# Second-layer edge aggregation: alternating one-hot buffers and PSUM halves, one-hots built a pair ahead in the tail bodies, and the last own-row addition moved behind the tail

A Trainium2 kernel in raw Bass, reviewed for correctness before it was run.

## The reference

~~~python
import numpy as np
import jax
import jax.numpy as jnp
def _softmax(x, axis=-1):
    return jax.nn.softmax(x, axis=axis)
def _gelu(x):
    return jax.nn.gelu(x, approximate=True)
def _silu(x):
    return jax.nn.silu(x)
def _sigmoid(x):
    return jax.nn.sigmoid(x)
def _layernorm(x, axis=-1, eps=1e-05):
    m = jnp.mean(x, axis=axis, keepdims=True)
    v = jnp.var(x, axis=axis, keepdims=True)
    return (x - m) / jnp.sqrt(v + eps)
def _scatter_add(tgt, idx, src, axis=0):
    return tgt.at[idx].add(src)
def _segment_sum(src, seg, n):
    return jax.ops.segment_sum(src, seg, n)
kernel_name = 'mk_gnn_preln_d2_gnn_r8_4cfd62'
def setup_inputs(seed: int=0):
    np.random.seed(seed)
    _w = jnp.asarray
    def _rec_inputs():
        import jax
        import jax.numpy as jnp
        _gk = jax.random.key(seed)
        x = -0.0003713 + 1 * jax.random.normal(jax.random.fold_in(_gk, 1), (6250, 128), jnp.float32)
        src = jax.random.randint(jax.random.fold_in(_gk, 2), (200000,), 0, 6250, jnp.int32)
        dst = jnp.minimum((6250 * jax.random.uniform(jax.random.fold_in(_gk, 3), (200000,)) ** 2.0).astype(jnp.int32), 49999)
        _o = jnp.argsort(dst, stable=True)
        src = src[_o]
        dst = dst[_o]
        edge_attr_64 = 0.000102155 + 1.00015 * jax.random.normal(jax.random.fold_in(_gk, 11), (200000, 64), jnp.float32)
        edge_weight = jax.random.uniform(jax.random.fold_in(_gk, 13), (200000,), jnp.float32, 0.0, 0.999999)
        return (x, src, dst, edge_attr_64, edge_weight)
    x, src, dst, edge_attr_64, edge_weight = _rec_inputs()
    def _L0_gnn_setup():
        import jax, jax.numpy as jnp
        import numpy as np
        N_NODES = 12500
        N_EDGES = 62500
        IN_CH = 128
        EDGE_CH = 64
        def _glorot(key, shape):
            fan_in, fan_out = (shape[0], shape[1])
            lim = (6.0 / (fan_in + fan_out)) ** 0.5
            return jax.random.uniform(key, shape, jnp.float32, -lim, lim)
        key = jax.random.key(seed)
        ks = jax.random.split(key, 14)
        x = jax.random.normal(ks[0], (N_NODES, IN_CH), jnp.float32)
        edge_index = jax.random.randint(ks[1], (2, N_EDGES), 0, N_NODES, jnp.int64)
        edge_attr = jax.random.normal(ks[2], (N_EDGES, EDGE_CH), jnp.float32)
        timestamps = jax.random.uniform(ks[3], (N_EDGES,), jnp.float32)
        We1 = _glorot(ks[4], (EDGE_CH, 2 * EDGE_CH))
        be1 = jnp.zeros((2 * EDGE_CH,), jnp.float32)
        We2 = _glorot(ks[5], (2 * EDGE_CH, IN_CH))
        be2 = jnp.zeros((IN_CH,), jnp.float32)
        Wt = _glorot(ks[6], (1, IN_CH))
        bt = jnp.zeros((IN_CH,), jnp.float32)
        Wn1 = _glorot(ks[7], (2 * IN_CH, IN_CH))
        bn1 = jnp.zeros((IN_CH,), jnp.float32)
        Wn2 = _glorot(ks[8], (IN_CH, IN_CH))
        bn2 = jnp.zeros((IN_CH,), jnp.float32)
        return {'x': x, 'edge_index': edge_index, 'edge_attr': edge_attr, 'timestamps': timestamps, 'We1': We1, 'be1': be1, 'We2': We2, 'be2': be2, 'Wt': Wt, 'bt': bt, 'Wn1': Wn1, 'bn1': bn1, 'Wn2': Wn2, 'bn2': bn2}
    _L0_gnn_all = _L0_gnn_setup()
    _L0_gnn_in = {k: v for k, v in _L0_gnn_all.items() if k in ('We1', 'be1', 'We2', 'be2', 'Wt', 'bt', 'Wn1', 'bn1', 'Wn2', 'bn2')}
    del _L0_gnn_all
    def _L1_gnn_setup():
        import jax, jax.numpy as jnp
        import numpy as np
        N_NODES = 6250
        key = jax.random.key(seed)
        ks = jax.random.split(key, 5)
        d_in, d_out = (128, 128)
        x = jax.random.normal(ks[0], (N_NODES, d_in), dtype=jnp.float32)
        edge_index = jax.random.randint(ks[1], (2, 100000), 0, N_NODES, dtype=jnp.int64)
        W1 = jax.random.normal(ks[2], (d_in, d_out), dtype=jnp.float32) * (1.0 / np.sqrt(d_in))
        b1 = jnp.zeros((d_out,), dtype=jnp.float32)
        W2 = jax.random.normal(ks[3], (d_out, d_out), dtype=jnp.float32) * (1.0 / np.sqrt(d_out))
        b2 = jnp.zeros((d_out,), dtype=jnp.float32)
        return {'x': x, 'edge_index': edge_index, 'W1': W1, 'b1': b1, 'W2': W2, 'b2': b2}
    _L1_gnn_all = _L1_gnn_setup()
    _L1_gnn_in = {k: v for k, v in _L1_gnn_all.items() if k in ('W1', 'b1', 'W2', 'b2')}
    del _L1_gnn_all
    return {'x': x, 'src': src, 'dst': dst, 'edge_attr_64': edge_attr_64, 'edge_weight': edge_weight, 'L0_gnn_We1': _L0_gnn_in['We1'], 'L0_gnn_be1': _L0_gnn_in['be1'], 'L0_gnn_We2': _L0_gnn_in['We2'], 'L0_gnn_be2': _L0_gnn_in['be2'], 'L0_gnn_Wt': _L0_gnn_in['Wt'], 'L0_gnn_bt': _L0_gnn_in['bt'], 'L0_gnn_Wn1': _L0_gnn_in['Wn1'], 'L0_gnn_bn1': _L0_gnn_in['bn1'], 'L0_gnn_Wn2': _L0_gnn_in['Wn2'], 'L0_gnn_bn2': _L0_gnn_in['bn2'], 'L1_gnn_W1': _L1_gnn_in['W1'], 'L1_gnn_b1': _L1_gnn_in['b1'], 'L1_gnn_W2': _L1_gnn_in['W2'], 'L1_gnn_b2': _L1_gnn_in['b2']}
def reference(x, src, dst, edge_attr_64, edge_weight, L0_gnn_We1, L0_gnn_be1, L0_gnn_We2, L0_gnn_be2, L0_gnn_Wt, L0_gnn_bt, L0_gnn_Wn1, L0_gnn_bn1, L0_gnn_Wn2, L0_gnn_bn2, L1_gnn_W1, L1_gnn_b1, L1_gnn_W2, L1_gnn_b2):
    import jax
    import jax.numpy as jnp
    def _L0_gnn_ref(x, edge_index, edge_attr, timestamps, We1, be1, We2, be2, Wt, bt, Wn1, bn1, Wn2, bn2):
        import jax, jax.numpy as jnp
        import numpy as np
        N_NODES = 12500
        N_EDGES = 62500
        IN_CH = 128
        EDGE_CH = 64
        def _glorot(key, shape):
            fan_in, fan_out = (shape[0], shape[1])
            lim = (6.0 / (fan_in + fan_out)) ** 0.5
            return jax.random.uniform(key, shape, jnp.float32, -lim, lim)
        ts = timestamps[:, None]
        ef = jax.nn.relu(edge_attr @ We1 + be1) @ We2 + be2
        tw = jax.nn.sigmoid(ts @ Wt + bt)
        ef = ef * tw
        row, col = (edge_index[0], edge_index[1])
        combined = jnp.concatenate([x[row], ef], axis=1)
        msg = jax.nn.relu(combined @ Wn1 + bn1) @ Wn2 + bn2
        out = jax.ops.segment_sum(msg, col, num_segments=x.shape[0])
        return out + x
    def _L1_gnn_ref(x, edge_index, W1, b1, W2, b2):
        import jax, jax.numpy as jnp
        import numpy as np
        N_NODES = 6250
        src, dst = (edge_index[0], edge_index[1])
        agg = jax.ops.segment_sum(x[src], dst, num_segments=x.shape[0])
        h = x + agg
        h = jax.nn.relu(h @ W1 + b1)
        h = h @ W2 + b2
        return jax.nn.relu(h)
    edge_index = jnp.stack([src, dst])
    h = jnp.maximum(_layernorm(x, axis=-1), 0.0)
    x = x + _L0_gnn_ref(h, edge_index, edge_attr_64, edge_weight, L0_gnn_We1, L0_gnn_be1, L0_gnn_We2, L0_gnn_be2, L0_gnn_Wt, L0_gnn_bt, L0_gnn_Wn1, L0_gnn_bn1, L0_gnn_Wn2, L0_gnn_bn2)
    h = jnp.maximum(_layernorm(x, axis=-1), 0.0)
    x = x + _L1_gnn_ref(h, edge_index, L1_gnn_W1, L1_gnn_b1, L1_gnn_W2, L1_gnn_b2)
    return x
_drawn_inputs = setup_inputs
def setup_inputs(seed=0):
    import zlib
    import numpy as np
    out = dict(_drawn_inputs(seed))
    spreads = {'L0_gnn_be1': (0.0, 0.1),
     'L0_gnn_be2': (0.0, 0.1),
     'L0_gnn_bt': (0.0, 0.65),
     'L0_gnn_bn1': (0.0, 0.1),
     'L0_gnn_bn2': (0.0, 0.1),
     'L1_gnn_b1': (0.0, 2.0),
     'L1_gnn_b2': (0.0, 2.0)}
    factors = {'edge_weight': 45.774, 'L0_gnn_Wt': 7.198}
    for name, (base, spread) in spreads.items():
        noise = np.random.default_rng([zlib.crc32(name.encode()), seed]).standard_normal(out[name].shape)
        drawn = base * np.exp(spread * noise) if base else spread * noise
        out[name] = jnp.asarray(drawn.astype(out[name].dtype))
    for name, factor in factors.items():
        out[name] = (out[name] * factor).astype(out[name].dtype)
    return out
~~~

## The kernel before

This version passed the check below.

Parts that the change does not touch are left out, as marked.

~~~python
from contextlib import ExitStack
import concourse.bass as bass
from concourse import mybir
F32 = mybir.dt.float32
F32R = mybir.dt.float32r
BF16 = mybir.dt.bfloat16
F16 = mybir.dt.float16
I32 = mybir.dt.int32
ALU = mybir.AluOpType
ACT = mybir.ActivationFunctionType
AX = mybir.AxisListType
P = 128
D = 128
K_EDGE = 64
N_NODES = 6250
N_EDGES = 200000
EPS = 1e-5
NT = -(-N_NODES // P)
GT = 7
NG = NT // GT
N_PAD = NT * P
assert NG * GT == NT
TB = 4
BLK = TB * P
RING = 4
NPAIR = -(-N_EDGES // (2 * BLK * RING)) * RING
NBODY = NPAIR // RING
NB = 2 * NPAIR
NTILE = NB * TB
E_PAD = NTILE * P
W_LOG2 = 6
W = 1 << W_LOG2
ACC = N_PAD + W
NBP = 98
NBJ = NB // NBP
assert NBP * NBJ == NB
MAX_SWEEPS = N_PAD // W + 1
FULL_TILES = N_EDGES // P
TAIL = N_EDGES % P
EDGE_TILES = FULL_TILES + (TAIL > 0)
PAD_ROWS = 16
assert NTILE - 2 * TB < EDGE_TILES
assert TAIL in (0, 32, 64, 96)
CW = 10
TP = NT + NT % 2
CK = CW * TP
VTS = (6, 6, 4, 4)
VT1 = 4
VH = max(VTS) // 2
VH1 = VT1 // 2
CB = 12
LC = NBODY - 1
NW0 = RING * LC
NLB = NW0 // CB
NSTEP = NLB // 2
LBODY = 2 * NSTEP - 1
NWIN = NW0 + CB * NSTEP
NWG = 3
NH = NWIN // NWG
CSUM = CW * NT
C_NODES = NWIN * CW
assert NLB * CB == NW0 and 2 * NSTEP == NLB and NWG * NH == NWIN and NH <= P and CK <= 512 and LBODY + 1 < NBODY
assert len(VTS) == RING
ROUND = 1.5 * 2.0 ** 23
VISIT = 2048
MAX_VISITS = -(-NTILE // min(min(VTS), VT1))
assert all(v % 2 == 0 for v in VTS + (VT1,)) and NTILE < VISIT and VISIT * (NTILE + 1) < 2 ** 24
SLOTS = ((), (), (0, 1, 2), (3, 4, 5), (6, 7), (), (8, 9), (10, 11))
assert sum(SLOTS, ()) == tuple(range(CB))
NP3 = 3
NSLOT = 4
def gnn_program(nc, x, ea, ew, src, src_tiles, dst_tiles, dst_blocks, We1, be1, We2, be2, Wt, bt, Wn1, bn1, Wn2, bn2,
                W1, b1, W2, b2, out):
    ctx = ExitStack()
    with ctx:
        def sb(name, shape, dt=F32):
            return ctx.enter_context(nc.sbuf_tensor(name, shape, dt))
        def sem(name):
            return ctx.enter_context(nc.semaphore(name))
        def dram(name, shape, dt=F32):
            return nc.dram_tensor(name, shape, dt, kind="Internal").ap()
# ... lines 82 to 113 left out
        EC = E_PAD // P
        CROW = CB * CW
        VP = max(max(VTS), VT1)
# ... lines 117 to 128 left out
        KEYS = 2 * (NTILE + VP)
# ... lines 130 to 165 left out
        idx = sb("idx", [P, RING, 2 * TB], I32)
        RROW = RING * 2 * TB * D
        big = sb("big", [P, RROW * NP3 // 2])
        assert RROW * NP3 // 2 == RROW + 2 * 2 * TB * D
        rows = big[:, 0:RROW].rearrange("p (u q t d) -> p u q t d", u=RING, q=2, t=TB)
        msg = big[:, RROW:RROW + 2 * 2 * TB * D].rearrange("p (m q t d) -> p m q t d", m=2, q=2, t=TB)
        rows1 = big[:, :].bitcast(BF16).rearrange("p (u q t i d) -> p u q t i d", u=RING, q=2, t=TB, i=NP3)
        PARTS = NSLOT * GT * D * NP3 // 2
        parts = big[:, 0:PARTS].bitcast(BF16).rearrange("p (s t i d) -> p s t i d", s=NSLOT, t=GT, i=NP3)
        ef = sb("ef", [P, 2, BLK])
        hot = sb("hot", [P, 2, 2, TB, W], F32R)
        hot_words = hot[:, :, :, :, :].rearrange("p m q t w -> p (m q t w)")
        efs = [ef, arena[:, sum(sizes):sum(sizes) + 2 * BLK].rearrange("p (q c) -> p q c", q=2)]
        assert RING % 2 == 0
        lefts = [a[:, 0:GT * D].rearrange("p (t d) -> p t d", t=GT) for a in
                 (ef[:, :, :].rearrange("p q c -> p (q c)"), hot_words.bitcast(F32))]
        h_stages = [big[:, i * GT * D:(i + 1) * GT * D].rearrange("p (t d) -> p t d", t=GT) for i in (0, 1)]
        biases = [big[:, i * GT * D:(i + 1) * GT * D].rearrange("p (t d) -> p t d", t=GT) for i in range(4)]
        assert 4 * GT * D <= RROW
        half_at = RROW + 2 * TB * D - GT * D
        stages, stages2 = ([a[:, 0:GT * D].rearrange("p (t d) -> p t d", t=GT) for a in pair] for pair in (
            (big[:, RROW + 2 * TB * D:], big[:, half_at:]),
            (ef[:, :, :].rearrange("p q c -> p (q c)"), big[:, half_at - GT * D:])))
        assert NBJ * BLK + 2 * NB <= half_at - GT * D and PARTS <= RROW + 2 * 2 * TB * D
        dst_b = big[0:NBP, 0:NBJ * BLK].bitcast(I32).rearrange("p (j c) -> p j c", j=NBJ)
        tleast_all, tgreat_all = (nodes_flat[:, i * NTILE:(i + 1) * NTILE].bitcast(I32) for i in (0, 1))
        meets, firsts = (nodes_flat[:, i * NTILE:(i + 1) * NTILE] for i in (2, 3))
        assert 4 * NTILE <= NT * D and NTILE == EC
        hot_sum = sb("hot_sum", [P, 2, 2, W], F32R)
        cand_row, span_row = hot_words[0:1, 0:NB].bitcast(F32), hot_words[0:1, NB:2 * NB].bitcast(I32)
        hot1 = hot[:, 0, 0, :, :].rearrange("p t w -> p (t w)").bitcast(BF16).rearrange("p (q t w) -> p q t w", q=2, t=TB)
        BANK = 512
        ps = ctx.enter_context(nc.psum_tensor("ps", [P, 8 * BANK], F32))
        p_hid = [ps[:, q * BANK:(q + 1) * BANK] for q in (0, 1)]
        p_ef = [ps[:, q * BANK:(q + 1) * BANK] for q in (3, 4)]
        p_pre = [ps[:, q * BANK:(q + 1) * BANK] for q in (5, 6)]
        p_hid2, p_ef2, p_pre2 = (ps[:, q * BANK:(q + 2) * BANK] for q in (0, 3, 5))
        p_agg = ps[:, 7 * BANK:7 * BANK + 4 * W].rearrange("p (q s w) -> p q s w", q=2, s=2)
        p_iota = ps[:, 7 * BANK + 4 * W:7 * BANK + 5 * W]
        p_c = [ps[:, q * BANK:q * BANK + CK] for q in (0, 1)]
        p_c0 = ps[:, 2 * BANK:2 * BANK + CK]
        p_stored, p_own = (ps[:, q * BANK:q * BANK + CROW] for q in (2, 3))
        p_turn, p_prod = ([ps[:, q * BANK:q * BANK + GT * D].rearrange("p (t d) -> p t d", t=GT) for q in pair]
                          for pair in ((0, 4), (2, 6)))
        ident = sb("ident", [P, P])
        x_loaded = [sem(f"x_loaded{g}") for g in range(NG)]
        params_loaded = sem("params_loaded")
        dst_loaded = sem("dst_loaded")
        wn1a_loaded = sem("wn1a_loaded")
        bn1_loaded = sem("bn1_loaded")
        dst_tiles_loaded = sem("dst_tiles_loaded")
        consts_made = sem("consts_made")
        base_made = sem("base_made")
        base_stored = sem("base_stored")
        base_loaded = sem("base_loaded")
        sweeps_made = sem("sweeps_made")
        dve_chain = sem("dve_chain")
        var_made = sem("var_made")
        root_made = sem("root_made")
        stats_made = sem("stats_made")
        normed = sem("normed")
# ... lines 227 to 267 left out
        slot1_free = sem("slot1_free")
        hot1_made = sem("hot1_made")
        acc1_added = sem("acc1_added")
        tile_ends_loaded = sem("tile_ends_loaded")
        tile_up_made = sem("tile_up_made")
# ... lines 273 to 283 left out
        rows_done = sem("rows_done")
        rows_added = sem("rows_added")
        parts_first = sem("parts_first")
        left_made = sem("left_made")
# ... lines 288 to 295 left out
        N_PARAMS = 14
        block = ctx.enter_context(nc.Block())
        def load_params(engine):
            return (engine.value_load(params[0:1, 0:1], min_val=1, max_val=MAX_SWEEPS),
                    engine.value_load(params[0:1, 1:2], min_val=0, max_val=NBODY - LBODY - 1),
                    engine.value_load(params[0:1, 2:3], min_val=LBODY + 1, max_val=MAX_SWEEPS * NBODY),
                    engine.value_load(params[0:1, 3:4], min_val=LBODY + 1, max_val=NBODY))
        def body_at(start, b):
            return nc.s_assert_within(start + b, 0, NBODY - 1,
                                      skip_runtime_bounds_check_because="b ends at NBODY - start")
# ... lines 306 to 316 left out
        def _(sp):
# ... lines 318 to 324 left out
            sp.dma_start(dst_t[:, :], dst_tiles).then_inc(dst_tiles_loaded, 16)
            for to, of in ((wn1b, Wn1[D:2 * D, :]), (we2, We2), (wn2, Wn2), (w1, W1), (w2, W2)):
                sp.dma_start(to[:, :], of).then_inc(params_loaded, 16)
            for q in (0, 1):
                sp.dma_start(we1[q * K_EDGE:(q + 1) * K_EDGE, :], We1).then_inc(params_loaded, 16)
            with nc.allow_non_contiguous_dma(reason="five columns"):
                for i, b in enumerate((be1, be2, bt, b1, Wt.rearrange("a p -> (a p)"))):
                    sp.dma_start(cols[:, i:i + 1], b.rearrange("(p a) -> p a", a=1)).then_inc(params_loaded, 16)
            for to, b in ((bn2_r, bn2), (b2_r, b2)):
                sp.dma_start(to[:, :], b.rearrange("(a d) -> a d", a=1).to_broadcast([P, D])).then_inc(params_loaded, 16)
            sp.dma_start(src_i, src_tiles).then_inc(src_loaded, 16)
            ew_v = ew.rearrange("p c -> (p c)").rearrange("(n c) -> n c", c=2 * BLK)
            def load_pair(at, b, u, first):
                pair = at * RING + u
                if not first:
                    for q in (0, 1):
                        sp.wait_ge(gathered[u][q], b * (16 * TB))
                sp.dma_start(idx[:, u, :], src[bass.ds(pair, 1), :, :].rearrange("a p t -> p (a t)"))\
                  .then_inc(idx_loaded[u], 16)
                if not first:
                    sp.wait_ge(hid_mm, b * (2 * RING) + (2 * u + 2 - 2 * RING))
                sp.dma_start(ea_s[:, u, :], ea[bass.ds(pair, 1), :, :].rearrange("a p c -> p (a c)"))\
                  .then_inc(ea_loaded[u], 16)
                if not first:
                    sp.wait_ge(ef_made, b * (2 * RING) + (2 * u + 2 - 2 * RING))
                sp.dma_start(tw[:, u, :, :].rearrange("p q c -> p (q c)"), ew_v[bass.ds(pair, 1), :].to_broadcast([P, 2 * BLK]))\
# ... lines 351 to 369 left out
            sp.wait_ge(table0_stored, 16 * NG)
            for to, of in ((tleast_all, tleast_d), (tgreat_all, tgreat_d)):
                sp.dma_start(to[0:NH, :], of.rearrange("(a n) -> a n", a=1).to_broadcast([NH, NTILE]))\
                  .then_inc(tile_ends_loaded, 16)
            for b in range(1, NBODY):
                for u in range(RING):
                    load_pair(b, b, u, False)
            sp.wait_ge(sweeps_made, 1)
            sweeps, start, total, bodies = load_params(sp)
            with sp.If(sweeps > 1):
                with sp.Fori(1, sweeps) as s:
# ... lines 381 to 394 left out
            for g in range(NG):
                sp.wait_ge(parts_made, g + 1)
                sp.dma_start(t1[:, g * GT:(g + 1) * GT, :], parts[:, g % NSLOT].rearrange("p t i d -> p t (i d)"))\
                  .then_inc(table1_stored[g % NSLOT], 16)
            def load_indices(b, u, done):
                for q in (0, 1):
                    sp.wait_ge(gathered1[u][q], done * (16 * TB))
                pair = body_at(start, b) * RING + u
                sp.dma_start(idx[:, u, :], src[bass.ds(pair, 1), :, :].rearrange("a p t -> p (a t)"))\
                  .then_inc(idx1_loaded[u], 16)
            with sp.Fori(1, NSTEP) as k:
                for t in range(2 * RING):
                    b = k * 2 + (t // RING - 1)
                    load_indices(b, t % RING, b)
            with sp.Fori(LBODY, bodies) as b:
                for u in range(RING):
                    load_indices(b, u, b)
            with sp.If(sweeps > 1):
                body = sp.alloc_register("body")
                sp.reg_mov(body, bodies)
                with sp.Fori(1, sweeps) as s:
                    with sp.Fori(0, bodies) as b:
                        done = sp.snap(body, min_val=1, max_val=MAX_SWEEPS * NBODY)
                        for u in range(RING):
                            load_indices(b, u, done)
                        sp.reg_add(body, body, 1)
            ov = out.rearrange("p (t d) -> p t d", d=D)
# ... lines 422 to 426 left out
        def _(pool):
            pool.memset(ident[:, :], 0.0).then_inc(consts_made, 1)
            pool.memset(ones[:, :].bitcast(F32), 1.0).then_inc(consts_made, 1)
            pool.iota(iota_s[:, :], pattern=[[1, W]], base=0, channel_multiplier=0,
                      allow_small_or_imprecise_dtypes=True).then_inc(consts_made, 1)
            for to, pattern, base, step in ((iota_b, [[1, P]], 0, 0), (iota_k, [[1, CK]], 0, 0),
                                            (blk_up, [[1, NB]], 1, 0),
                                            (win_low, [[0, 1]], 0, CW), (win_off, [[CK, NWIN]], 0, 0)):
# ... lines 435 to 443 left out
            for g in range(NG):
                x_g = xs[:, g * GT:(g + 1) * GT, :]
                pool.wait_ge(normed, g + 1)
                pool.tensor_tensor(x_g, x_g, stages[g % 2], ALU.add).then_inc(xh_made, 1)
            def gather_block(table, to, u, q, landed, edges=TB):
                for t in range(TB):
                    n = P if t < edges else PAD_ROWS
                    at = q * TB + t
                    pool.indirect_dma_start(
                        to(u, q, t)[0:n], None, table,
                        bass.IndirectOffsetOnAxis(ap=idx[0:n, u, at:at + 1], axis=0))\
                        .then_inc(landed[u][q], 16)
            def gather_pair(table, to, u, landed):
                for q in (0, 1):
                    gather_block(table, to, u, q, landed)
            def gather_last(table, to, landed):
                for q in (0, 1):
                    gather_block(table, to, RING - 1, q, landed, EDGE_TILES - (NTILE - (2 - q) * TB))
# ... lines 462 to 523 left out
        def _(act):
# ... lines 525 to 592 left out
            act.wait_ge(sweeps_made, 1)
            sweeps, start, total, bodies = load_params(act)
            with act.If(sweeps > 1):
                with act.Fori(1, sweeps) as s:
# ... lines 597 to 617 left out
            def step(k, last):
                act.wait_ge(rows_done, k * 3 + 1)
                load_sums(act, k * (2 * CB) + CB)
                move_counts(k, sum(SLOTS[:5], ()))
                if not last:
                    act.wait_ge(rows_done, k * 3 + 2)
                    load_sums(act, k * (2 * CB) + 2 * CB)
# ... lines 625 to 629 left out
            load_sums(act, 2 * CB)
            with act.Fori(1, NSTEP - 1) as k:
                step(k, False)
            step(NSTEP - 1, True)
            act.wait_ge(acc1_added, total * (2 * RING))
            act.wait_ge(rows_added, 3 * NSTEP + 1)
            for g in (0, 1):
                act.activation(h_stages[g], acc_group(g), ACT.Copy).then_inc(h_staged, 1)
# ... lines 638 to 645 left out
        def _(pe):
# ... lines 647 to 665 left out
            pe.wait_ge(params_loaded, 16 * N_PARAMS)
            hot_f = hot[:, :, :, :, :].bitcast(F32)
            def hidden_products(b, u, n, first):
                pe.wait_ge(ea_loaded[u], b * 16 + 16)
                if not first:
                    pe.wait_ge(hid_made, n)
                for q in (0, 1):
# ... lines 673 to 675 left out
            def edge_products(n, first):
                for q in (0, 1):
                    if q == 0:
                        pe.wait_ge(hid_made, n + 2)
                    if not first and q == 0:
                        pe.wait_ge(ef_made, n)
                    i = pe.matmul(p_ef[q], we2[:, :], hid[:, q, :], start=True, stop=True)
                i.then_inc(ef_mm, 2)
            def message_products(n, m, first):
                for q in (0, 1):
                    if q == 0:
                        pe.wait_ge(ef_made, n + 2)
                        if not first:
                            pe.wait_ge(pre_made, n)
                    for t in range(TB):
# ... lines 691 to 693 left out
            def aggregate(n, m, first):
                pe.wait_ge(msg_made, n + 2)
                pe.wait_ge(hot_made, n + 2)
                if not first:
                    pe.wait_ge(acc_added, n)
                for q in (0, 1):
                    for t in range(TB):
                        pe.matmul(p_agg[:, q, 0, :], msg[:, m, q, t, :], hot_f[:, m, q, t, :],
                                  start=(t == 0), stop=(t == TB - 1))
                pe.wait_ge(hot_summed, n + 2)
                i = pe.matmul(p_agg[0:1, :, 1, :], ones[:, :], hot_sum[:, m, :, :], start=True, stop=True)
                i.then_inc(agg_mm, 1)
            seen = pe.alloc_register("seen")
            pe.reg_mov(seen, 0)
            def count_edges(win, moved, to, hots, keys, tiles, half):
                entry = pe.value_load(win_row[0:1, bass.ds(win, 1)], min_val=0, max_val=VISIT * (NTILE + 1) - 1)
                visits = nc.s_assert_within((entry // VISIT + (tiles - 1)) // tiles, 1, MAX_VISITS,
                                            skip_runtime_bounds_check_because="the entry's form")
                pe.wait_ge(c_moved, moved)
                pe.matmul(to[:, 0:2], zeros[:, 0:P], zeros[:, 0:2], start=True, stop=False, skip_group_check=True)
                with pe.Fori(0, visits):
                    used = pe.snap(seen, min_val=0, max_val=NWIN * MAX_VISITS * 2)
                    for h in (0, 1):
                        pe.wait_ge(c_hot, used + (h + 1))
                        for t in range(h * half, h * half + tiles // 2):
                            m = pe.matmul(to, hots[:, t, :], keys[:, t, :], start=False, stop=True, skip_group_check=True)
                        m.then_inc(c_hot_free, 1)
                    pe.reg_add(seen, seen, 2)
                pe.matmul(to[:, 0:2], zeros[:, 0:P], zeros[:, 0:2], start=False, stop=True, skip_group_check=True)\
                  .then_inc(c_built, 1)
            def count_early(b, u):
# ... lines 725 to 751 left out
                aggregate(s * NB + (NB - 4), 0, False)
                aggregate(s * NB + (NB - 2), 1, False)
            pe.wait_ge(nodes_made, NG)
            pe.sem_inc(c_moved, 1)
            sweep(0, True)
            pe.wait_ge(sweeps_made, 1)
            sweeps, start, total, bodies = load_params(pe)
            with pe.If(sweeps > 1):
                with pe.Fori(1, sweeps) as s:
                    sweep(s, False)
            pe.wait_ge(c_moved, NW0 + 1)
            for g in range(NG):
                pe.wait_ge(acc_staged, g + 1)
                if g >= 2:
                    pe.wait_ge(x1_made, g - 1)
                for u in range(GT):
                    i = pe.matmul(p_prod[g % 2][:, u, :], stages[g % 2][:, u, :], wn2[:, :], start=True, stop=True)
                i.then_inc(upd_mm, 1)
            pe.sem_inc(slot1_free, 2 * RING)
            for g in range(NG):
                pe.wait_ge(normed1, g + 1)
                if g >= 2:
                    pe.wait_ge(acc1_made, g - 1)
                for u in range(GT):
                    i = pe.transpose(p_turn[g % 2][:, u, :], nodes[:, g * GT + u, :], ident[:, :])
                i.then_inc(turned1, 1)
            pe.wait_ge(acc1_made, NG)
            def sum_rows(b, u):
                n = b * (2 * RING) + 2 * u
                pe.wait_ge(hot1_made, n + 2)
                for q in (0, 1):
                    pe.wait_ge(gathered1[u][q], b * (16 * TB) + 16 * TB)
                    for t in range(TB):
                        for p in range(NP3):
                            i = pe.matmul(p_agg[:, q, 0, :], rows1[:, u, q, t, p, :], hot1[:, q, t, :],
                                          start=(t == 0 and p == 0), stop=(t == TB - 1 and p == NP3 - 1))
                i.then_inc(slot1_free, 1)
            def count_late(k, i):
                count_edges(k * CB + (NW0 + i), k * CB + (NW0 + i), p_c[i % 2], hot_src1, hot_key1, VT1, VH1)
            def row_sums(to, sums):
                for a in range(NT):
                    m = pe.matmul(to, nodes[:, a, :], sums[:, :, a, :], start=(a == 0), stop=(a == NT - 1))
                m.then_inc(rows_done, 1)
            def stored_rows(l, added):
                pe.wait_ge(sums_loaded, l * 16 + 16)
                pe.wait_ge(rows_added, added)
                row_sums(p_stored, stored_sums)
            def own_rows(k, added):
                pe.wait_ge(c_moved, k * CB + (NW0 + CB + 1))
                pe.wait_ge(rows_added, added)
                row_sums(p_own, own_sums)
            pe.wait_ge(normed1, NG)
            stored_rows(0, 1)
            for u in range(RING):
                sum_rows(0, u)
                if u:
                    for i in range(4 * u - 4, 4 * u):
                        count_late(0, i)
                if u == RING - 1:
                    stored_rows(1, 2)
            with pe.Fori(1, NSTEP) as k:
                for t in range(2 * RING):
                    sum_rows(k * 2 + (t // RING - 1), t % RING)
                    if t == 0:
                        own_rows(k - 1, k * 3 - 2)
# ... lines 817 to 820 left out
                    for i in SLOTS[t]:
                        count_late(k, i)
            own_rows(NSTEP - 1, 3 * NSTEP - 2)
            with pe.Fori(LBODY, total) as b:
                for u in range(RING):
                    sum_rows(b, u)
            pe.wait_ge(acc1_added, total * (2 * RING))
            pe.wait_ge(rows_added, 3 * NSTEP + 1)
            for g in range(NG + 1):
                if g < NG:
# ... lines 831 to 846 left out
        def _(dve):
# ... lines 848 to 906 left out
            def first_windows():
# ... lines 908 to 916 left out
                settle()
            def next_windows(done, n):
                dve.tensor_scalar(rel[:, :], rel[:, :], float(W), None, ALU.subtract).then_inc(done, 1)
                dve.tensor_scalar(base_now[:, :], base_now[:, :], W, N_PAD, ALU.add, ALU.min).then_inc(done, 1)
                dve.wait_ge(done, n * 2 + 2)
                dve.sem_inc(windows_moved, 1)
            iota_t, iota1_t = (p_iota.rearrange("p (a w) -> p a w", a=1).to_broadcast([P, n, W]) for n in (2 * TB, TB))
            def one_hot(to, iota, b, u, q):
                at = b * (RING * 2 * TB) + (2 * u + q) * TB
                r = rel[:, bass.ds(at, TB)].rearrange("p (t a) -> p t a", a=1).to_broadcast([P, TB, W])
                return dve.tensor_tensor(to[:, q, :, :], iota, r, ALU.is_equal)
            dve.wait_ge(base_loaded, 32)
            dve.wait_ge(consts_made, 10)
# ... lines 930 to 942 left out
            settle()
            chain(dve.tensor_scalar(params[:, 1:2], params[:, 1:2], NBODY - LBODY - 1, None, ALU.min))
            settle()
            chain(dve.tensor_scalar(params[:, 3:4], params[:, 1:2], -1, NBODY, ALU.mult, ALU.add))
# ... lines 947 to 949 left out
            dve.wait_ge(sweeps_made, 1)
            sweeps, start, total, bodies = load_params(dve)
            dve.wait_ge(dst_tiles_loaded, 16)
            first_windows()
            dve.wait_ge(acc_zeroed, 1)
            chain(dve.memset(p_agg, 0.0))
            def window_base(blk):
                return dve.value_load(base_now[0:1, bass.ds(blk, 1)], min_val=0, max_val=N_PAD)
            def add_sums(total, blk, pairs):
                starts = [window_base(blk + q) for q in (0, 1)]
                dve.wait_ge(agg_mm, pairs)
                for q, at in enumerate(starts):
                    to = acc[:, :, bass.ds(at, W)]
                    dve.wait_ge(acc_added, total + q)
                    dve.tensor_tensor(to, p_agg[:, q, :, :], to, ALU.add).then_inc(acc_added, 1)
            def messages(n, s, b, u):
                dve.wait_ge(pre_mm, n + 2)
# ... lines 967 to 970 left out
            def pair_hots0(b, u):
                at = b * (RING * 2 * TB) + 2 * u * TB
                r = rel[:, bass.ds(at, 2 * TB)].rearrange("p (t a) -> p t a", a=1).to_broadcast([P, 2 * TB, W])
                dve.tensor_tensor(hot[:, u % 2, :, :, :].rearrange("p q t w -> p (q t) w"), iota_t, r, ALU.is_equal)\
                   .then_inc(hot_made, 2)
            def sum_hots(n, m):
                dve.wait_ge(hot_made, n + 2)
                with nc.allow_low_precision("sums of four zeros and ones"):
                    dve.tensor_reduce(hot_sum[:, m, :, :], hot[:, m, :, :, :].rearrange("p q t w -> p q w t"), AX.X, ALU.add)\
                       .then_inc(hot_summed, 2)
            def weigh(n, u):
# ... lines 982 to 1073 left out
            def sweep(s, counted):
                for u in range(RING):
                    pair_step(s, 0, u, u)
                    if counted and u < NWG:
                        window_entries(u)
                    if counted and u == NWG:
                        edge_keys()
                        dve.wait_ge(win_loaded, 16)
# ... lines 1082 to 1120 left out
                for t in range(g * GT, (g + 1) * GT):
                    i = dve.bn_stats(stats[:, t, :], xs[:, t, :])
                i.then_inc(x1_stats, 1)
            dve.wait_ge(x1_stats, NG)
            layer_norm_scales(2)
            first_windows()
            for g in range(NG + 1):
                if g == 1:
                    dve.wait_ge(parts_second, 1)
                    dve.tensor_tensor(parts[:, 0, :, 2, :], lefts[0], parts[:, 0, :, 1, :], ALU.subtract).then_inc(parts_made, 1)
                if g < NG:
                    dve.wait_ge(parts_first, g + 1)
                    if g >= 2:
                        dve.wait_ge(parts_made, g - 1)
                    dve.tensor_tensor(lefts[g % 2], nodes[:, g * GT:(g + 1) * GT, :], parts[:, g % NSLOT, :, 0, :],
                                      ALU.subtract).then_inc(left_made, 1)
                m = g - 1
                if m >= 1:
                    dve.wait_ge(parts_second, m + 1)
                    dve.tensor_tensor(parts[:, m % NSLOT, :, 2, :], lefts[m % 2], parts[:, m % NSLOT, :, 1, :],
                                      ALU.subtract).then_inc(parts_made, 1)
            for g in range(NG):
                dve.wait_ge(turned1, g + 1)
                dve.tensor_copy(acc_group(g), p_turn[g % 2]).then_inc(acc1_made, 1)
            chain(dve.tensor_scalar(dense_edges, dst_t[:, :], float(C_NODES), -float(2 * N_PAD), ALU.is_lt, ALU.mult))
            settle()
            chain(dve.tensor_tensor(rel[:, :], rel[:, :], dense_edges, ALU.add))
            chain(dve.tensor_copy(p_iota, iota_s[:, :]))
            settle()
            dve.wait_ge(acc1_made, NG)
            def add_sums1(starts, added, total, pairs):
                dve.wait_ge(rows_added, added)
                dve.wait_ge(slot1_free, pairs + 2 * RING)
                for q, at in enumerate(starts):
                    to = acc[:, 0, bass.ds(at, W)]
                    dve.wait_ge(acc1_added, total + q)
                    dve.tensor_tensor(to, p_agg[:, q, 0, :], to, ALU.add).then_inc(acc1_added, 1)
            def pair_hots(b, u):
                for q in (0, 1):
                    one_hot(hot1, iota1_t, b, u, q).then_inc(hot1_made, 1)
            def pair_bases(b, u):
                return [window_base(b * (2 * RING) + 2 * u + q) for q in (0, 1)]
            def pair_sums(starts, n, u, added):
                add_sums1(starts, added, n * (2 * RING) + 2 * u, n * RING + u + 1)
            dve.wait_ge(keys_moved, 1)
            for i in (0, 1):
                dve.wait_ge(c_stored[i], 16 + 16 * (NW0 // 2))
            dve.sem_inc(rows_added, 1)
            def add_rows(p_rows, done, at, blocks):
                dve.wait_ge(rows_done, done + 1)
                dve.wait_ge(acc1_added, blocks)
                to = acc[:, 0, bass.ds(at, CROW)]
                dve.tensor_tensor(to, p_rows, to, ALU.add).then_inc(rows_added, 1)
            def add_stored(l, done, blocks):
                add_rows(p_stored, done, l * CROW, blocks)
            def add_own(k, done, blocks):
                add_rows(p_own, done, k * CROW + NLB * CROW, blocks)
            def slot(k, b, u, windows, added):
                at = body_at(start, b)
                pair_hots(at, u)
                starts = pair_bases(at, u)
                for i in windows:
                    window_hots(window_entry(k * CB + (NW0 + i), VT1), hot_src1, hot_key1, src_b1, key1, VT1, VH1)
                pair_sums(starts, b, u, added)
            for u in range(RING):
                slot(0, 0, u, range(4 * u - 4, 4 * u) if u else (), 1 if u < 2 else 2)
                if u == 1:
                    add_stored(0, 0, 4)
            with dve.Fori(1, NSTEP) as k:
                for t in range(2 * RING):
                    b = k * 2 + (t // RING - 1)
                    slot(k, b, t % RING, SLOTS[t], k * 3 + (-1, 0, 1, 1, 2, 2, 2, 2)[t])
                    blocks = b * (2 * RING) + (2 * (t % RING) + 2)
                    if t == 0:
                        add_stored(k * 2 - 1, k * 3 - 2, blocks)
                    if t == 1:
                        add_own(k - 1, k * 3 - 1, blocks)
                    if t == 3:
                        add_stored(k * 2, k * 3, blocks)
            add_stored(NLB - 1, 3 * NSTEP - 2, LBODY * 2 * RING)
            dve.wait_ge(rows_added, 3 * NSTEP)
            add_own(NSTEP - 1, 3 * NSTEP - 1, LBODY * 2 * RING)
            with dve.Fori(LBODY, bodies) as b:
                for u in range(RING):
                    pair_hots(body_at(start, b), u)
                    pair_sums(pair_bases(body_at(start, b), u), b, u, 3 * NSTEP + 1)
            with dve.If(sweeps > 1):
                body = dve.alloc_register("body")
                dve.reg_mov(body, bodies)
                with dve.Fori(1, sweeps) as s:
                    done = dve.snap(body, min_val=0, max_val=MAX_SWEEPS * NBODY)
                    dve.wait_ge(acc1_added, done * (2 * RING))
                    next_windows(rel1_made, s - 1)
                    with dve.Fori(0, bodies) as b:
                        done = dve.snap(body, min_val=0, max_val=MAX_SWEEPS * NBODY)
                        for u in range(RING):
                            pair_hots(body_at(start, b), u)
                            pair_sums(pair_bases(body_at(start, b), u), done, u, 3 * NSTEP + 1)
                        dve.reg_add(body, body, 1)
            b2_g = b2_r[:, :].rearrange("p (a d) -> p a d", a=1).to_broadcast([P, GT, D])
            for g in range(NG):
                x_g, y = xs[:, g * GT:(g + 1) * GT, :], stages2[g % 2]
                dve.wait_ge(out_mm, g + 1)
                dve.tensor_tensor(y, p_prod[g % 2], b2_g, ALU.add).then_inc(out_chain, 1)
                dve.wait_ge(out_chain, g + 1)
                dve.scalar_tensor_tensor(out=x_g, in0=y, scalar=0.0, in1=x_g, op0=ALU.max, op1=ALU.add)\
                   .then_inc(out_made, 1)
def kernel(x, src, dst, edge_attr_64, edge_weight, **w):
    import numpy as np
    import concourse.bacc as bacc
    from concourse.bass_utils import run_bass_kernel_spmd
    x, src, dst, ea, ew = (np.asarray(a) for a in (x, src, dst, edge_attr_64, edge_weight))
    extra = E_PAD - N_EDGES
    src = np.pad(src, (0, extra))
    dst = np.pad(dst, (0, extra), mode="edge")
    ea = np.pad(ea, ((0, extra), (0, 0)))
    arrays = {
        "x": np.pad(x, ((0, N_PAD - N_NODES), (0, 0))).reshape(P, NT * D),
        "ea": ea.reshape(NPAIR, 2, BLK, K_EDGE).transpose(0, 1, 3, 2).reshape(NPAIR, P, BLK),
        "ew": np.pad(ew, (0, extra)).reshape(P, E_PAD // P),
        "src": src.reshape(NPAIR, 2 * TB, P).transpose(0, 2, 1),
        "src_tiles": src.reshape(NTILE, P).T,
        "dst_tiles": dst.reshape(NTILE, P).T,
        "dst_blocks": dst.reshape(NBP, NBJ, BLK),
    }
    names = {"We1": "L0_gnn_We1", "be1": "L0_gnn_be1", "We2": "L0_gnn_We2", "be2": "L0_gnn_be2", "Wt": "L0_gnn_Wt",
             "bt": "L0_gnn_bt", "Wn1": "L0_gnn_Wn1", "bn1": "L0_gnn_bn1", "Wn2": "L0_gnn_Wn2", "bn2": "L0_gnn_bn2",
             "W1": "L1_gnn_W1", "b1": "L1_gnn_b1", "W2": "L1_gnn_W2", "b2": "L1_gnn_b2"}
# ... lines 1249 to 1252 left out
    args = {k: nc.dram_tensor(f"in_{k}", a.shape, mybir.dt.from_np(a.dtype), kind="ExternalInput").ap()
            for k, a in arrays.items()}
    out = nc.dram_tensor("out", (P, NT * D), F32, kind="ExternalOutput").ap()
# ... lines 1256 to 1259 left out
~~~

## The change

The second layer's gathered-row sums used one one-hot buffer and one PSUM slice, so VectorE and TensorE took turns on every pair of blocks. The change gives even and odd pairs their own one-hot buffer (`hot1s`) and their own half of `p_agg`. In the tail bodies VectorE then builds the next pair's one-hots before it adds the current pair's sums. The last `add_own` moves after the tail loop, so the tail need not wait for that product.

~~~diff
--- before.py
+++ after.py
@@ -192,9 +192,10 @@
         meets, firsts = (nodes_flat[:, i * NTILE:(i + 1) * NTILE] for i in (2, 3))
         assert 4 * NTILE <= NT * D and NTILE == EC
         hot_sum = sb("hot_sum", [P, 2, 2, W], F32R)
         cand_row, span_row = hot_words[0:1, 0:NB].bitcast(F32), hot_words[0:1, NB:2 * NB].bitcast(I32)
-        hot1 = hot[:, 0, 0, :, :].rearrange("p t w -> p (t w)").bitcast(BF16).rearrange("p (q t w) -> p q t w", q=2, t=TB)
+        hot1s = [hot[:, 0, i, :, :].rearrange("p t w -> p (t w)").bitcast(BF16).rearrange("p (q t w) -> p q t w", q=2, t=TB)
+                 for i in (0, 1)]
         BANK = 512
         ps = ctx.enter_context(nc.psum_tensor("ps", [P, 8 * BANK], F32))
         p_hid = [ps[:, q * BANK:(q + 1) * BANK] for q in (0, 1)]
         p_ef = [ps[:, q * BANK:(q + 1) * BANK] for q in (3, 4)]
@@ -778,13 +779,15 @@
             pe.wait_ge(acc1_made, NG)
             def sum_rows(b, u):
                 n = b * (2 * RING) + 2 * u
                 pe.wait_ge(hot1_made, n + 2)
+                if not (isinstance(b, int) and n < 4):
+                    pe.wait_ge(acc1_added, b * (2 * RING) + (2 * u - 2))
                 for q in (0, 1):
                     pe.wait_ge(gathered1[u][q], b * (16 * TB) + 16 * TB)
                     for t in range(TB):
                         for p in range(NP3):
-                            i = pe.matmul(p_agg[:, q, 0, :], rows1[:, u, q, t, p, :], hot1[:, q, t, :],
+                            i = pe.matmul(p_agg[:, q, u % 2, :], rows1[:, u, q, t, p, :], hot1s[u % 2][:, q, t, :],
                                           start=(t == 0 and p == 0), stop=(t == TB - 1 and p == NP3 - 1))
                 i.then_inc(slot1_free, 1)
             def count_late(k, i):
                 count_edges(k * CB + (NW0 + i), k * CB + (NW0 + i), p_c[i % 2], hot_src1, hot_key1, VT1, VH1)
@@ -1147,22 +1150,28 @@
             chain(dve.tensor_tensor(rel[:, :], rel[:, :], dense_edges, ALU.add))
             chain(dve.tensor_copy(p_iota, iota_s[:, :]))
             settle()
             dve.wait_ge(acc1_made, NG)
-            def add_sums1(starts, added, total, pairs):
+            def add_sums1(starts, added, total, pairs, u):
                 dve.wait_ge(rows_added, added)
                 dve.wait_ge(slot1_free, pairs + 2 * RING)
                 for q, at in enumerate(starts):
                     to = acc[:, 0, bass.ds(at, W)]
                     dve.wait_ge(acc1_added, total + q)
-                    dve.tensor_tensor(to, p_agg[:, q, 0, :], to, ALU.add).then_inc(acc1_added, 1)
+                    dve.tensor_tensor(to, p_agg[:, q, u % 2, :], to, ALU.add).then_inc(acc1_added, 1)
             def pair_hots(b, u):
                 for q in (0, 1):
-                    one_hot(hot1, iota1_t, b, u, q).then_inc(hot1_made, 1)
+                    one_hot(hot1s[u % 2], iota1_t, b, u, q).then_inc(hot1_made, 1)
             def pair_bases(b, u):
                 return [window_base(b * (2 * RING) + 2 * u + q) for q in (0, 1)]
             def pair_sums(starts, n, u, added):
-                add_sums1(starts, added, n * (2 * RING) + 2 * u, n * RING + u + 1)
+                add_sums1(starts, added, n * (2 * RING) + 2 * u, n * RING + u + 1, u)
+            def body_sums(at, n, added):
+                pair_hots(at, 0)
+                for u in range(RING):
+                    if u + 1 < RING:
+                        pair_hots(at, u + 1)
+                    pair_sums(pair_bases(at, u), n, u, added)
             dve.wait_ge(keys_moved, 1)
             for i in (0, 1):
                 dve.wait_ge(c_stored[i], 16 + 16 * (NW0 // 2))
             dve.sem_inc(rows_added, 1)
@@ -1197,14 +1206,12 @@
                         add_own(k - 1, k * 3 - 1, blocks)
                     if t == 3:
                         add_stored(k * 2, k * 3, blocks)
             add_stored(NLB - 1, 3 * NSTEP - 2, LBODY * 2 * RING)
-            dve.wait_ge(rows_added, 3 * NSTEP)
-            add_own(NSTEP - 1, 3 * NSTEP - 1, LBODY * 2 * RING)
             with dve.Fori(LBODY, bodies) as b:
-                for u in range(RING):
-                    pair_hots(body_at(start, b), u)
-                    pair_sums(pair_bases(body_at(start, b), u), b, u, 3 * NSTEP + 1)
+                body_sums(body_at(start, b), b, 3 * NSTEP)
+            add_own(NSTEP - 1, 3 * NSTEP - 1, bodies * (2 * RING))
+            dve.wait_ge(rows_added, 3 * NSTEP + 1)
             with dve.If(sweeps > 1):
                 body = dve.alloc_register("body")
                 dve.reg_mov(body, bodies)
                 with dve.Fori(1, sweeps) as s:
@@ -1212,11 +1219,9 @@
                     dve.wait_ge(acc1_added, done * (2 * RING))
                     next_windows(rel1_made, s - 1)
                     with dve.Fori(0, bodies) as b:
                         done = dve.snap(body, min_val=0, max_val=MAX_SWEEPS * NBODY)
-                        for u in range(RING):
-                            pair_hots(body_at(start, b), u)
-                            pair_sums(pair_bases(body_at(start, b), u), done, u, 3 * NSTEP + 1)
+                        body_sums(body_at(start, b), done, 3 * NSTEP + 1)
                         dve.reg_add(body, body, 1)
             b2_g = b2_r[:, :].rearrange("p (a d) -> p a d", a=1).to_broadcast([P, GT, D])
             for g in range(NG):
                 x_g, y = xs[:, g * GT:(g + 1) * GT, :], stages2[g % 2]
~~~

## The check

The check is the build for the chip, then a run in the instruction-level simulator with its race detector on. The run must end, and the outputs must be finite and agree with the reference within bounds. The ways it can end:

A. it passes
B. a data race: two accesses to the same memory (SBUF, PSUM or DRAM) that nothing orders, a PSUM bank conflict among them
C. a semaphore race: a wait that different increments can meet, or an increment or clear that is not ordered with a wait and can change what the wait sees
D. deadlock or hang: instructions wait on each other for ever, whether the build finds the cycle, the simulator stops, or the run times out
E. NaN or inf turns up in an output or on the way
F. wrong values: finite, but they differ from the reference by more than the check allows
G. a read of memory that was never written or still holds another tile's data, or an access out of bounds
H. the build refuses the kernel: no space, an operand or instruction that the hardware rules do not allow, or a check of the builder such as low-precision accumulation
I. the chip stops the program with an error

## The review, before the run

**PSUM bank 7 (least trusted).** `p_agg` is `ps[:, 7 * BANK:7 * BANK + 4 * W]`, columns 3584–3839. `p_iota` follows at 3840–3903. Bank 7 spans 3584–4095, so both `s` halves of `p_agg` and the iota lie in one bank, across all 128 partitions. The Trainium skill's "PSUM — Partial Sum Buffer" page says two engines on the same bank and quadrant collide even at disjoint columns, and that ordering must be by bank.

Before the change, layer 1 alternated strictly. VectorE ran `pair_hots(u)` (reads `p_iota`) and PE ran `sum_rows(u)` after `hot1_made`. VectorE then waited on `slot1_free`, read `p_agg`, and only afterwards issued the next one-hots. PE could not be in bank 7 while VectorE was.

`body_sums` breaks that turn-taking. For global pair k at u=0:
- `pair_hots(at, 0)` brings `hot1_made` to 2k+2, which releases `sum_rows`. It issues 2·4·3 = 24 matmuls into `p_agg[:, q, 0, :]`.
- VectorE goes straight on to `pair_hots(at, 1)`. Its input `iota1_t` is `p_iota` in bank 7, and no wait stands between.
- VectorE then waits for `slot1_free` of pair k and reads `p_agg[:, q, 0, :]`.
- PE already has `hot1_made` for pair k+1. Its new wait, `acc1_added >= b * (2 * RING) + (2 * u - 2)`, covers only pair k-1. PE may therefore write `p_agg[:, q, 1, :]` during VectorE's read.

So two pairs of accesses to bank 7 have no order. The new wait protects bytes, not the bank. The tail always runs at least one body, because `start` is capped at `NBODY - LBODY - 1` = 49-15-1 = 33 and `bodies` is then at least 16 against `LBODY` = 15. Elsewhere the kernel keeps concurrent PSUM users apart by bank: `p_c` uses banks 0 and 1, `p_stored` bank 2, `p_own` bank 3.

The `slot` path still issues `pair_hots`, windows, `pair_sums` in order, so it keeps the old alternation. One doubt remains. Layer 0 also shares bank 7 between `p_iota` and `p_agg`, and its `pair_step` order is not shown. If it overlaps them and passed, the check does not look at banks.

**`hot1s` bytes.** Each is 256 words of `hot[:, 0, i]`, giving 512 bf16 = 2·4·64, so they are disjoint. Both lie inside the old `lefts[1]` (896 words), so earlier readers are ordered as they were for `hot1`. `pair_hots(u+1)` reuses the buffer of pair u-1, whose `slot1_free` VectorE already waited for. Safe.

**`p_agg` bytes.** Reusing a half needs pair k-2 added, so `acc1_added >= 2(k-1)`, which is exactly the new wait. The first two pairs skip it correctly. `start=True` clears written-bits over the bank but leaves the other half's data, and each group closes before the next opens. Safe.

**`hot1_made`.** Two increments per pair, all from VectorE in order. Up to four may now be pending, but `n + 2` still names pair k. Safe.

**`rows_added`.** 1 initial, 1 for the first stored block, 3·7 in the loop and 1 more give 24 = `3 * NSTEP`. Tail pairs wait for 24. `add_own` raises it to 25, which VectorE, PE and ACT wait for. Safe.

**Moved `add_own`.** It waits for `rows_done` 24 and `acc1_added >= bodies * 8`, which is the count when the tail ends. `own_rows` on PE waits for `rows_added` 22 and precedes the tail, so there is no cycle. Nothing rewrites bank 3 until PE has passed `rows_added` 25. Safe.

**Deadlock.** PE's pair k needs one-hots k and additions k-2. VectorE's addition k needs PE's pair k. Later sweeps use the same counts through `done`. No cycle.

**Numerics, shapes, build.** Same bf16 parts and fp32 sums, with only the order of one addition changed. The add and the one-hot each take one PSUM input.

Chances: A 22%, B 69%, C 3%, D 2%, E 0.5%, F 1%, G 1%, H 0.5%, I 1%.
Forecast: B.

## The result

The version failed with a data race.

~~~text
PsumBankConflict: PSUM bank conflict (core 0): PE WRITE(ps) and the earlier DVE READ(ps) both use PSUM bank 7, partitions 0-31, and nothing orders them: the earlier instruction is DVE instruction #4035 and engine PE is only synchronized with DVE instructions through #4033. Two engines may not access one 2048-byte PSUM bank within the same 32-partition quadrant at the same time, reads included and whether or not their bytes overlap (here partitions 0-127 on DVE and 0-127 on PE): the bank is one single-ported RAM per partition and the hardware does not arbitrate. On trn2 the NEFF runs to completion and NRT reports TRAINIUM_NC_ERROR_TYPE_PSUM_COLLISION (NRT_EXEC_COMPLETED_WITH_ERR, code 1004), a colliding read can return corrupted data and a colliding Activation or DVE write is mostly dropped; measured for every pairing of a PE write, an Activation read or write and a DVE read or write in one block, clean across quadrants and across banks. Order the two with a semaphore wait, or put them on different banks. (neuron-cc's scheduler fences such pairs, in a pass concourse does not run; Tile serializes the accesses to each PSUM bank.)
Prior Instruction I-54661 : DVE TensorTensor out=[dt.bfloat16@hot_set+768:[[2048, 128], [1, 256]]] in=[dt.float32@ps_set+3840:[[4096, 128], [0, 4], [1, 64]], dt.float32@rel_set:R[DVE_tmp_54666][[1568, 128], [1, 4], [0, 64]]] op=AluOpType.is_equal  update:S[hot1_made]++1
Current Instruction I-26509 :  PE Matmult wait:S[gathered100]>=R[PE_tmp_26506] out=[dt.float32@ps_set+3584:[[4096, 128], [1, 64]]] in=[dt.bfloat16@hot_set:[[2048, 128], [1, 64]], dt.bfloat16@big_set:[[12288, 128], [1, 128]]] start_tensor_calc=True stop_tensor_calc=False tile_size=(128, 128) tile_position=(0, 0) 
~~~

## The repair

A later version passed the same check. Against the failing version:

~~~diff
--- before.py
+++ after.py
@@ -197,18 +197,19 @@
                  for i in (0, 1)]
         BANK = 512
         ps = ctx.enter_context(nc.psum_tensor("ps", [P, 8 * BANK], F32))
         p_hid = [ps[:, q * BANK:(q + 1) * BANK] for q in (0, 1)]
         p_ef = [ps[:, q * BANK:(q + 1) * BANK] for q in (3, 4)]
         p_pre = [ps[:, q * BANK:(q + 1) * BANK] for q in (5, 6)]
         p_hid2, p_ef2, p_pre2 = (ps[:, q * BANK:(q + 2) * BANK] for q in (0, 3, 5))
         p_agg = ps[:, 7 * BANK:7 * BANK + 4 * W].rearrange("p (q s w) -> p q s w", q=2, s=2)
         p_iota = ps[:, 7 * BANK + 4 * W:7 * BANK + 5 * W]
+        p_sums = [ps[:, q * BANK:q * BANK + 2 * W].rearrange("p (q w) -> p q w", q=2) for q in (5, 6)]
         p_c = [ps[:, q * BANK:q * BANK + CK] for q in (0, 1)]
         p_c0 = ps[:, 2 * BANK:2 * BANK + CK]
         p_stored, p_own = (ps[:, q * BANK:q * BANK + CROW] for q in (2, 3))
         p_turn, p_prod = ([ps[:, q * BANK:q * BANK + GT * D].rearrange("p (t d) -> p t d", t=GT) for q in pair]
                           for pair in ((0, 4), (2, 6)))
         ident = sb("ident", [P, P])
         x_loaded = [sem(f"x_loaded{g}") for g in range(NG)]
         params_loaded = sem("params_loaded")
         dst_loaded = sem("dst_loaded")
@@ -780,19 +781,19 @@
             def sum_rows(b, u):
                 n = b * (2 * RING) + 2 * u
                 pe.wait_ge(hot1_made, n + 2)
                 if not (isinstance(b, int) and n < 4):
                     pe.wait_ge(acc1_added, b * (2 * RING) + (2 * u - 2))
                 for q in (0, 1):
                     pe.wait_ge(gathered1[u][q], b * (16 * TB) + 16 * TB)
                     for t in range(TB):
                         for p in range(NP3):
-                            i = pe.matmul(p_agg[:, q, u % 2, :], rows1[:, u, q, t, p, :], hot1s[u % 2][:, q, t, :],
+                            i = pe.matmul(p_sums[u % 2][:, q, :], rows1[:, u, q, t, p, :], hot1s[u % 2][:, q, t, :],
                                           start=(t == 0 and p == 0), stop=(t == TB - 1 and p == NP3 - 1))
                 i.then_inc(slot1_free, 1)
             def count_late(k, i):
                 count_edges(k * CB + (NW0 + i), k * CB + (NW0 + i), p_c[i % 2], hot_src1, hot_key1, VT1, VH1)
             def row_sums(to, sums):
                 for a in range(NT):
                     m = pe.matmul(to, nodes[:, a, :], sums[:, :, a, :], start=(a == 0), stop=(a == NT - 1))
                 m.then_inc(rows_done, 1)
             def stored_rows(l, added):
@@ -1151,19 +1152,19 @@
             chain(dve.tensor_copy(p_iota, iota_s[:, :]))
             settle()
             dve.wait_ge(acc1_made, NG)
             def add_sums1(starts, added, total, pairs, u):
                 dve.wait_ge(rows_added, added)
                 dve.wait_ge(slot1_free, pairs + 2 * RING)
                 for q, at in enumerate(starts):
                     to = acc[:, 0, bass.ds(at, W)]
                     dve.wait_ge(acc1_added, total + q)
-                    dve.tensor_tensor(to, p_agg[:, q, u % 2, :], to, ALU.add).then_inc(acc1_added, 1)
+                    dve.tensor_tensor(to, p_sums[u % 2][:, q, :], to, ALU.add).then_inc(acc1_added, 1)
             def pair_hots(b, u):
                 for q in (0, 1):
                     one_hot(hot1s[u % 2], iota1_t, b, u, q).then_inc(hot1_made, 1)
             def pair_bases(b, u):
                 return [window_base(b * (2 * RING) + 2 * u + q) for q in (0, 1)]
             def pair_sums(starts, n, u, added):
                 add_sums1(starts, added, n * (2 * RING) + 2 * u, n * RING + u + 1, u)
             def body_sums(at, n, added):
                 pair_hots(at, 0)
~~~

## Which parts matter

Each of these was run through the same check:

- only the part of the repair at lines 206 to 206 (from `p_c = [ps[:, q * BANK:q * BANK + CK] for q in (0, 1)]`) of the failing version: failed with a data race, as before
- the repair without its part at lines 789 to 789 (from `i = pe.matmul(p_agg[:, q, u % 2, :], rows1[:, u, q, t, p, :], hot1s[u `) of the failing version: failed with a data race, as before
- the repair without its part at lines 1160 to 1160 (from `dve.tensor_tensor(to, p_agg[:, q, u % 2, :], to, ALU.add).then_inc(acc`) of the failing version: gave wrong values ("output 0 (6250, 128): relative error 2.181e-01 (under 2e-2 is asked for); farthest at (3655, 81): 105.06159973144531 for -5.759153366088867")

## Why

**The fault.** `p_agg = ps[:, 7 * BANK:7 * BANK + 4 * W]` occupies columns 3584 to 3839 and `p_iota` occupies 3840 to 3903. Bank 7 covers 3584 to 4095, so both parity halves of `p_agg` and the iota table lie in one bank on all 128 partitions. The two engines therefore need an order over the whole bank, even though their bytes are disjoint.

The old tail had that order because VectorE and PE took turns. VectorE built pair u's one-hots, waited for `slot1_free`, added the sums, and only then read `p_iota` for pair u+1. `body_sums` ends this: `pair_hots(at, u + 1)` is issued before the wait inside `pair_sums`.

**How the message comes about.** `pair_hots(at, 0)` makes two `hot1_made` increments, and PE's `pe.wait_ge(hot1_made, n + 2)` is then met. VectorE continues at once with `pair_hots(at, 1)`, which reads `p_iota`, while PE, once its rows are gathered, may write `p_agg`. PE's added wait on `acc1_added` covers older additions only.

The printed operands fit this:
- `ps_set+3840` is `p_iota`, and `ps_set+3584` is `p_agg` at q=0, s=0.
- `hot_set+768` counts bf16 elements: `hot1s[1]` starts at 512 and its q=1 block is 256 further. The VectorE instruction is the second one-hot of an odd u.
- PE reads `hot_set` at 0 and `big_set` at 0, which is u=0, q=0, t=0, p=0.

Synchronization through #4033 with a conflict at #4035 fits two one-hots of u=0 followed by two of u=1. That numbering is an inference. Which tail trip or sweep it was is not settled.

**A second pair, not reported.** Once one-hots k+1 exist, PE may write half `s=1` while VectorE still reads half `s=0` for the addition. This also has no order and also lies in bank 7. The run stopped at the first conflict.

**The repair.** `p_sums` puts even pairs in bank 5 and odd pairs in bank 6.
- The iota read in bank 7 no longer meets a layer-1 `sum_rows` write.
- The addition from one parity no longer meets the other parity's write.
- Reuse of one bank two pairs later is ordered by the existing `acc1_added` wait.

This is the tool's own remedy, "put them on different banks". It cures the fault and does not merely hide it.

**What each part does.**
- The `p_sums` line alone fails as before, since it only names a view.
- Without the PE line, the write stays in bank 7 and the race remains.
- Without the VectorE line, no race is reported, but the additions take finite leftovers from `p_agg`, and the relative error is 2.181e-01.

So moving PE's output removes the race, and moving VectorE's read keeps the values right. The doubled `hot1s`, the moved `add_own` and its `rows_added` counts are unchanged by the repair, and the repaired version passed with them.

**Not settled.** It was not run whether both halves could share one bank other than 7. By the tool's rule, the unreported pair above would then conflict.

## On a chip

By the tool message and the Trainium skill's "PSUM — Partial Sum Buffer" page, the chip does not arbitrate such accesses: where they overlap in time it raises `PSUM_COLLISION`, the run ends with status 1004, and the colliding read can return wrong data. Here that read is the iota input of the one-hots, so wrong one-hots and wrong sums could follow. This kernel was not run on a chip.

## The review in hindsight

The review was right, and it named the very pair that the tool reported. The deciding step was to take the bank as the unit of conflict: "Bank 7 spans 3584–4095, so both `s` halves of `p_agg` and the iota lie in one bank". It then followed the lookahead past the missing wait: "VectorE goes straight on to `pair_hots(at, 1)`. Its input `iota1_t` is `p_iota` in bank 7, and no wait stands between." The remark "The new wait protects bytes, not the bank" states the fault exactly.

It also listed the addition's read against the next pair's write. The run neither confirmed nor denied that pair, because it stopped earlier.

The one weak spot is the reserve "If it overlaps them and passed, the check does not look at banks", which kept 22% on passing. The definition of case B already counts a PSUM bank conflict, so that doubt could have been closed without the omitted layer-0 code.

## What to carry to other kernels

When a change lets one engine run ahead by doubling a buffer, list every PSUM bank that either engine touches in the overlapped stretch, including constant tables read from PSUM. Two column halves of one bank on the same partitions are not a double buffer between engines: give each half its own bank and check what else uses that bank at the time, or order the accesses with a semaphore. A wait that protects the reused bytes need not protect their neighbours in the bank. When an output is moved to another bank, move its reader in the same change, or the reader takes whatever the old place holds.
